# A change to a kernel

A Trainium2 kernel in raw Bass. Each change is traced through the code before it is run; then its result is given, and at the end why.

## The inputs

From the reference program:

~~~python
kernel_name = 'mk_seq_preln_d2_jaxref_r4_6d495f'
~~~

The reference program's inputs, by name, type and shape:

~~~text
L0_attn_hidden_states: float32 [8, 1024, 256]
L0_attn_Wq: float32 [256, 256]
L0_attn_bq: float32 [256]
L0_attn_Wk: float32 [256, 256]
L0_attn_bk: float32 [256]
L0_attn_Wv: float32 [256, 256]
L0_attn_bv: float32 [256]
L0_attn_Wo: float32 [256, 256]
L0_attn_bo: float32 [256]
L0_attn_rel_W: float32 [3, 512]
L0_attn_rel_b: float32 [3]
L0_attn_logical_bias: float32 [16, 3]
L0_attn_gate_W: float32 [16, 256]
L0_attn_gate_b: float32 [16]
L0_ffn_weight_fp8: float32 [256, 256]
L0_ffn_bias: float32 [256]
L0_ffn_input_scale: float32 [1]
L0_ffn_weight_scale: float32 [1]
L1_attn_ln1_w: float32 [256]
L1_attn_in_proj_w: float32 [1024, 256]
L1_attn_conv_w: float32 [512, 1, 4]
L1_attn_conv_b: float32 [512]
L1_attn_x_proj_w: float32 [48, 512]
L1_attn_dt_proj_w: float32 [512, 16]
L1_attn_dt_proj_b: float32 [512]
L1_attn_A_log: float32 [512, 16]
L1_attn_Dp: float32 [512]
L1_attn_out_proj_w: float32 [256, 512]
L1_attn_ln2_w: float32 [256]
L1_attn_fc_w: float32 [1024, 256]
L1_attn_proj_w: float32 [256, 1024]
L1_ffn_w_gate: int32 [768, 256]
L1_ffn_w_up: int32 [768, 256]
L1_ffn_w_down: int32 [256, 768]
~~~

## The kernel

This version passes the check below. Parts that the changes do not touch are left out, as marked.

~~~python
import concourse.bass as bass
from concourse import mybir
from concourse.alu_op_type import AluOpType as ALU
from contextlib import ExitStack
ACT = mybir.ActivationFunctionType
F32 = mybir.dt.float32
BF16 = mybir.dt.bfloat16
I32 = mybir.dt.int32
U32 = mybir.dt.uint32
P = 128
BIG = 3.0e38
LN_EPS = 1e-5
B, S, D = 8, 1024, 256
NT = S // P
TILES = B * NT
DC = D // P
H = 16
HD = D // H
HG = 4
# ... lines 20 to 25 stand in the diff
    eng.wait_ge(sem, value)
def alone(eng, sem, value, own):
    if isinstance(value, int) and value <= 0:
        return
    eng.wait_ge(sem, value)
    eng.sem_inc(own, 1)
def attention(nc, x_in, wqk, wvg, bqk, rows, ident_in, parts_d, x_out):
# ... lines 33 to 36 left out
    NPH, NDH = len(POOL_HEADS), len(DVE_HEADS)
    LAG = 2
    TINY, HUGE = 1e-15, 1e15
# ... lines 40 to 46 stand in the diff
        w_vg = sb("w_vg", [P, DC, D + H + 6])
        w_o = sb("w_o", [P, DC, D])
        w_dj = sb("w_dj", [P, DC, 2, P])
        b_qk = sb("b_qk", [P, 4])
        row = sb("row", [P, 2 * D + H + 3 + 3 * H])
        b_v, b_o = row[:, 0:D], row[:, D:2 * D]
        b_g = row[:, 2 * D:2 * D + H + 3]
        lbk = row[:, 2 * D + H + 3:2 * D + H + 3 + 3 * H].rearrange("p (k h) -> p k h", k=3)
# ... lines 55 to 61 stand in the diff
        rho = sb("rho", [P, H])
        csgn = sb("csgn", [P, H])
        cdT = sb("cdT", [P, DC])
        sgT = sb("sgT", [P, DC])
# ... lines 66 to 70 left out
        mhalf = sb("mhalf", [P, 1])
# ... lines 72 to 79 left out
        small = sb("small", [P, 2 * NT, H + 2])
        K6 = sb("K6", [KROWS, H, S], BF16)
        V = [sb(f"V{i}", [P, NT, H, 2 * HD]) for i in range(2)]
        Dj = sb("Dj", [P, 2, 2 * S])
        Q6 = [sb(f"Q6_{i}", [KROWS, H, P], BF16) for i in range(2)]
        R = [[sb(f"R{i}_{k}", [P, S]) for k in range(2)] for i in range(2)]
        RT = sb("RT", [P, S])
        R2 = sb("R2", [P, S])
# ... lines 88 to 99 stand in the diff
        ps_o = psum("ps_o", [P, HG, P])
        ps_m = psum("ps_m", [P, 4 * P])
        w_in = sem("w_in")
        w_ready = sem("w_ready")
        w_step = sem("w_step")
        x_in_s = sem("x_in_s")
        x_free = sem("x_free")
        ln_step = sem("ln_step")
        rstd_ok = sem("rstd_ok")
        pm = sem("pm")
        pm_free = sem("pm_free")
        om = sem("om")
        om_free = sem("om_free")
        hi_ok = sem("hi_ok")
        rem_ok = sem("rem_ok")
        mid_ok = sem("mid_ok")
        lo_ok = sem("lo_ok")
        parts_w = sem("parts_w")
        k6_in = sem("k6_in")
        q6_in = sem("q6_in")
        ge_ok = sem("ge_ok")
        gp_ok = sem("gp_ok")
        gate_ok = sem("gate_ok")
        kap_ok = sem("kap_ok")
        a12_ok = sem("a12_ok")
        v_ok = sem("v_ok")
        cur_ok = sem("cur_ok")
        rel_step = sem("rel_step")
        rel_d = sem("rel_d")
        rel_exp = sem("rel_exp")
        rel_sum = sem("rel_sum")
        rel_y0 = sem("rel_y0")
        rel_t = sem("rel_t")
        rel_y = sem("rel_y")
        p_ok = sem("p_ok")
# ... lines 135 to 138 left out
        eT_ok = sem("eT_ok")
        gT_ok = sem("gT_ok")
# ... lines 141 to 145 left out
        pv_ok = sem("pv_ok")
        o_ok = sem("o_ok")
        rinv_ok = sem("rinv_ok")
# ... lines 149 to 155 stand in the diff
        def pool_rem(pool, p):
            alone(pool, hi_ok, p + 1, pool_own)
            nc.gpsimd.tensor_tensor(qkf[:], qkf[:], parts[:, 0], ALU.subtract).then_inc(rem_ok, 1)
        def pool_lo(pool, p):
            alone(pool, mid_ok, p + 1, pool_own)
            nc.gpsimd.tensor_tensor(parts[:, 2], qkf[:], parts[:, 1], ALU.subtract).then_inc(lo_ok, 1)
        def pool_rel(pool, t, k, n):
            alone(pool, rel_step, 2 * t + 2, pool_own)
            d = Dj[:, n:n + 1, bass.ds(((t // NT) % 2) * S, S)].rearrange("p a s -> p (a s)")
            nc.gpsimd.tensor_tensor((R[k][1], R2)[n][:], d, RT[:], ALU.subtract).then_inc(rel_d, 1)
        def pool_sum(pool, t, k, n):
            if n == 0:
                alone(pool, rel_exp, 3 * t + 3, pool_own)
                nc.gpsimd.tensor_tensor(RT[:], R[k][0][:], R[k][1][:], ALU.add).then_inc(rel_sum, 1)
            else:
                alone(pool, rel_sum, 2 * t + 1, pool_own)
                nc.gpsimd.tensor_tensor(RT[:], RT[:], R2[:], ALU.add).then_inc(rel_sum, 1)
        def pool_t(pool, t):
            alone(pool, rel_y0, 2 * t + 2, pool_own)
            nc.gpsimd.tensor_tensor(RT[:], RT[:], R2[:], ALU.mult).then_inc(rel_t, 1)
        def pool_p(pool, t, k, n):
            if n == 0:
                alone(pool, rel_y, t + 1, pool_own)
            nc.gpsimd.tensor_tensor(R[k][n][:], R[k][n][:], R2[:], ALU.mult).then_inc(p_ok, 1)
        def pool_f(pool, t, k, h):
# ... lines 181 to 185 left out
            nc.gpsimd.tensor_scalar(r[:], R[k][1][:], rho[:, h:h + 1], 0.0, ALU.mult, ALU.add).then_inc(fp_step, 1)
            alone(pool, fp_step, i + 1, pool_own)
            nc.gpsimd.tensor_tensor(r[:], r[:], R[k][0][:], ALU.add).then_inc(fp_ok, 1)
        def pool_gT(pool, p):
            alone(pool, eT_ok, p + 1, pool_own)
            nc.gpsimd.tensor_scalar(eT[:], eT[:], HUGE, 1.0, ALU.min, ALU.add).then_inc(gT_ok, 1)
        def pool_ge(pool, p):
            alone(pool, ge_ok, p + 1, pool_own)
            nc.gpsimd.tensor_scalar(ge[:], ge[:], HUGE, 1.0, ALU.min, ALU.add).then_inc(gp_ok, 1)
        def pool_kappa(pool, p, par, ib):
            alone(pool, gate_ok, p + 1, pool_own)
            nc.gpsimd.tensor_tensor(small[:, bass.ds(par * NT + ib, 1), 0:H], cn[:].unsqueeze(1), gate[:].unsqueeze(1),
                                    ALU.mult).then_inc(kap_ok, 1)
# ... lines 199 to 201 left out
        def dve_ln(dve, p, k):
            wait(dve, x_in_s, 16 * p + 16)
            nc.vector.bn_stats(stats[:], xt[:, k, :]).then_inc(ln_step, 1)
            alone(dve, ln_step, 3 * p + 1, dve_own)
            nc.vector.bn_aggr(mv[:], stats[:]).then_inc(ln_step, 1)
            dve.wait_ge(ln_step, 3 * p + 2)
            nc.vector.tensor_scalar(ve[:], mv[:, 1:2], LN_EPS, None, ALU.add).then_inc(ln_step, 1)
        def dve_xn(dve, p, k):
            wait(dve, rstd_ok, p + 1)
            nc.vector.tensor_scalar(xn[:], xt[:, k, :], mv[:, 0:1], rstd[:, 0:1],
                                    ALU.subtract, ALU.mult).then_inc(x_free, 1)
        def dve_qk(dve, p):
# ... lines 214 to 221 left out
        def dve_v(dve, p, par, ib):
            wait(dve, pm, 4 * p + 4)
            nc.vector.tensor_tensor(V[par][:, bass.ds(ib, 1), :, 0:HD].rearrange("p o h d -> p (o h) d"),
                                    ps_m[:, 0:D].rearrange("p (h d) -> p h d", d=HD),
                                    b_v.rearrange("p (h d) -> p h d", d=HD), ALU.add).then_inc(v_ok, 1)
            wait(dve, a12_ok, p)
            nc.vector.tensor_tensor(zg[:], ps_m[:, D:D + H + 2], b_misc[:], ALU.add).then_inc(pm_free, 1)
        def dve_gate(dve, p):
            wait(dve, gp_ok, p + 1)
            nc.vector.reciprocal(gate[:], ge[:]).then_inc(gate_ok, 1)
# ... lines 232 to 274 left out
        def act_xT(act, p):
            wait(act, pm, 4 * p + 1)
            nc.scalar.copy(xnT[:].rearrange("p c t -> p (c t)"), ps_m[:, 0:D]).then_inc(pm_free, 1)
# ... lines 278 to 295 left out
        def act_hi(act, p):
            wait(act, parts_w, 16 * p + 16)
            wait(act, pm_free, 4 * p + 3 + 1)
            nc.scalar.copy(parts[:, 0], qkf[:]).then_inc(hi_ok, 1)
        def act_mid(act, p):
            wait(act, rem_ok, p + 1)
            nc.scalar.copy(parts[:, 1], qkf[:]).then_inc(mid_ok, 1)
        def act_gate(act, p, par, ib):
            wait(act, pm_free, 4 * p + 4 + 1)
            wait(act, gate_ok, p)
            nc.scalar.activation(ge[:], zg[:, 0:H], ACT.Exp, scale=-1.0).then_inc(ge_ok, 1)
            nc.scalar.copy(small[:, bass.ds(par * NT + ib, 1), H:H + 2], zg[:, H:H + 2].unsqueeze(1)).then_inc(a12_ok, 1)
# ... lines 308 to 342 left out
        def pe_xT(pe, p, o_done):
            wait(pe, x_free, p + 1 + 2)
            pe_m(pe, p, 0, o_done)
            for c in range(DC):
                last = nc.tensor.transpose(ps_m[:, c * P:(c + 1) * P], xn[:, c * P:(c + 1) * P], ident[:])
            last.then_inc(pm, 1)
# ... lines 349 to 357 left out
        def pe_d(pe, p, o_done):
            pe_m(pe, p, 1, o_done)
            for i in range(2):
                for c in range(DC):
                    nc.tensor.matmul(ps_m[:, i * P:(i + 1) * P], w_dj[:, c, i, :],
                                     xnT[:, c, :], start=(c == 0), stop=(c == DC - 1))
# ... lines 364 to 369 left out
        def pe_v(pe, p, o_done):
            pe_m(pe, p, 3, o_done)
            for c in range(DC):
                last = nc.tensor.matmul(ps_m[:, 0:D + H + 2], xnT[:, c, :], w_vg[:, c, 0:D + H + 2],
                                        start=(c == 0), stop=(c == DC - 1))
            last.then_inc(pm, 1)
# ... lines 376 to 408 left out
        def pe_oT(pe, o, p_done):
            wait(pe, o_ok, o + 1)
            wait(pe, pm_free, p_done + 1)
            wait(pe, om_free, 3 * o + 1)
# ... lines 413 to 415 left out
        def pe_aT(pe, o, p_done):
            wait(pe, pm_free, p_done + 1)
            wait(pe, om_free, 3 * o + 2)
# ... lines 419 to 421 left out
        def pe_wo(pe, o, p_done):
            wait(pe, pm_free, p_done + 1)
            wait(pe, om_free, 3 * o + 3)
# ... lines 425 to 428 left out
        parts_v = parts_d.rearrange("k (m p) t -> p k m t", p=P)
        def sp_x(sp, p, k):
            alone(sp, x_in_s, 16 * p, sp_own)
            alone(sp, x_free, p + 1, sp_own)
            sp.dma_start(xt[:, k, :], x_in[bass.ds((p % TILES) * P, P), :]).then_inc(x_in_s, 16)
        def sp_parts(sp, p):
            alone(sp, parts_w, 16 * p + 16, sp_own)
            alone(sp, lo_ok, p + 1, sp_own)
            sp.dma_start(parts_v[:, :, :, bass.ds((p % TILES) * P, P)], parts[:]).then_inc(parts_w, 16)
        def sp_keys(sp, b):
            alone(sp, parts_w, 16 * NT * (b + 1) + 16, sp_own)
            for g in range(HG):
                alone(sp, k6_in, 96 * (HG * b + g), sp_own)
                alone(sp, qk_ok, H * (NT * b - 1) + HG * g + HG, sp_own)
                for s, part in enumerate(K_PART):
# ... lines 444 to 449 stand in the diff
            for s, part in enumerate(Q_PART):
                sp.dma_start(Q6[k][HD * s:HD * s + HD, :, :],
                             parts_d[part, 0:D, bass.ds(t * P, P)].rearrange("(h d) t -> d h t", d=HD)
                             ).then_inc(q6_in, 16)
        def sp_xr(sp, o):
            alone(sp, st, 16 * o, sp_own)
            sp.dma_start(xr[:], x_in[bass.ds(o * P, P), :]).then_inc(xr_in, 16)
        def sp_out(sp, o):
            alone(sp, om_free, 3 * o + 4, sp_own)
# ... lines 459 to 465 stand in the diff
                        body(eng, first + k, k, par, k, True, True, True, before=par if k else 1 - par)
                with eng.Fori(1, NT // 2 - ends) as i:
                    for k in range(2):
                        body(eng, first + 2 * i + k, k, par, 2 * i + k, True, True, True, before=par)
# ... lines 470 to 478 stand in the diff
            pairs(0, 1, 0, 0)
            with eng.Fori(0, (B - 2) // 2) as j:
                for par in (1, 0):
                    b = 2 * j + (1 if par else 2)
# ... lines 483 to 485 left out
            with eng.Fori(1, NT // 2 - 1) as i:
                for k in range(2):
                    body(eng, (B - 1) * NT + 2 * i + k, k, 1, 2 * i + k, False, True, True, before=1)
            for k in range(2):
                body(eng, TILES - 2 + k, k, 1, NT - 2 + k, False, True, k == 0, before=1)
            finish(eng)
# ... lines 492 to 503 stand in the diff
                    sp_x(sp, t + AHEAD, 1 - k)
                if look:
# ... lines 506 to 512 left out
                if batch is not None:
                    sp_keys(sp, batch)
            def finish(sp):
                sp_out(sp, TILES - 2)
# ... lines 517 to 560 stand in the diff
                for n in range(2 * look):
                    pool_rel(pool, t + 1, 1 - k, n)
                if pro:
# ... lines 564 to 586 left out
            def finish(pool):
                pool_xrb(pool, TILES - 1)
            nc.gpsimd.memset(mhalf[:], -0.5)
            for v in V:
# ... lines 591 to 612 stand in the diff
                    if u + 1 < H:
                        dve_f(dve, t, k, u + 1)
                    dve_s(dve, t, k, u)
# ... lines 616 to 633 left out
                    if look and u == 15:
                        dve_f(dve, t + 1, 1 - k, 0)
            def finish(dve):
# ... lines 637 to 649 stand in the diff
                                        w_vg[:, :, rj:rj + 1].broadcast_to([P, DC, P]), ALU.subtract)
# ... lines 651 to 707 stand in the diff
                    if u >= LAG:
                        act_at(act, t, u - LAG)
                    elif post:
# ... lines 711 to 733 left out
            def finish(act):
                for u in range(H - LAG, H):
                    act_at(act, TILES - 1, u)
                act_aT(act, TILES - 2)
                act_o(act, TILES - 1)
# ... lines 739 to 758 stand in the diff
                if u % HG in THIRDS:
                    j = (u - 7) // HG if u % HG == 3 else u // HG - 2
                    if j >= 0:
# ... lines 762 to 796 left out
            def finish(pe):
# ... lines 798 to 801 left out
                pe_wo(pe, TILES - 2, 4 * TILES + 3)
                for u in (3, 4, 5):
                    pv_step(pe, TILES, 1, 1, True, u)
# ... lines 805 to 814 stand in the diff
def norm_stats(nc, dve, x, stats, mv, ve, step, base, own):
    for i in range(G):
        last = nc.vector.bn_stats(stats[:, i, :], x[:, i, :])
    last.then_inc(step, 1)
    alone(dve, step, base + 1, own)
    for i in range(G):
        last = nc.vector.bn_aggr(mv[:, i, :], stats[:, i, :])
    last.then_inc(step, 1)
    dve.wait_ge(step, base + 2)
    nc.vector.tensor_scalar(ve[:].unsqueeze(2), mv[:, :, 1:2], LN_EPS, None, ALU.add).then_inc(step, 1)
def norm_apply(nc, dve, out, x, mv, rstd):
    for i in range(G):
# ... lines 827 to 833 stand in the diff
    with ExitStack() as ctx:
        sb = lambda name, shape, dt=F32: ctx.enter_context(nc.sbuf_tensor(name, shape, dt))
        two = lambda name, shape, dt=F32: [sb(f"{name}{i}", shape, dt) for i in range(2)]
        sem = lambda name: ctx.enter_context(nc.semaphore(name))
        EPS2 = LN_EPS * LN_EPS
        ident = sb("b_ident", [P, P])
# ... lines 840 to 849 left out
        mhalf = sb("b_mhalf", [P, 2, G])
# ... lines 851 to 870 left out
        ps_t = [ctx.enter_context(nc.psum_tensor(f"b_ps_t{i}", [P, 2, DC, P], F32)) for i in range(2)]
# ... lines 872 to 874 left out
        w_in, w_ok = sem("b_w_in"), sem("b_w_ok")
        x_in_s, x_free = sem("b_x_in"), sem("b_x_free")
# ... lines 877 to 886 left out
        pool_own, dve_own, sp_own, act_own = (sem(f"b_{e}_own") for e in ("pool", "dve", "sp", "act"))
# ... lines 888 to 904 left out
        def _(sp):
# ... lines 906 to 926 left out
            def body(i, k, s0, s1, s2, s3, s4, s5):
# ... lines 928 to 963 left out
                if s3:
                    g = i - 2
                    alone(sp, st_bT, 16 * g + 32, sp_own)
                    alone(sp, btc_ok, g + 1, sp_own)
# ... lines 968 to 973 stand in the diff
            for done in (st_sz, st_xv, st_dT, st_bc, st_bT, st_dt, st_dx):
                sp.wait_ge(done, 16 * GROUPS + 32)
        @block.gpsimd
        def _(pool):
            nc.gpsimd.memset(mhalf[:], -0.5).then_inc(pool_own, 1)
            pool.wait_ge(pool_own, 1)
            pool.wait_ge(w_in, 16 * 10)
            def body(i, k, s0, s1, s2, s3, s4, s5):
                if s0:
                    alone(pool, a_step, 3 * (i + 1) + 3, pool_own)
                    nc.gpsimd.tensor_tensor(rstd[:], ve[:], mhalf[:, 0], ALU.pow).then_inc(ra_ok, 1)
                if s1:
                    alone(pool, b_step, 4 * i + 4, pool_own)
                    nc.gpsimd.tensor_tensor(rstd2[:], ve2[:], mhalf[:], ALU.pow).then_inc(rb_ok, 1)
            loop(pool, body)
        @block.vector
        def _(dve):
# ... lines 991 to 993 left out
            dve.wait_ge(w_in, 16 * 10)
            nc.vector.reciprocal(rs[:], sc[:, 0:1]).then_inc(w_ok, 1)
            nc.vector.tensor_scalar(w[:], w[:], sc[:, 1:2], None, ALU.mult).then_inc(w_ok, 1)
            dve.wait_ge(w_ok, 3)
            for done, n in ((y_free, 2), (c_ok, 4 * CH), (sx_ok, CH), (ar_ok, 2), (dx_ok, 4), (tt_ok, 8), (tx_ok, 8),
                            (i_free, 2), (t_free, 2)):
                dve.sem_inc(done, n)
            def sums(x, st, out, step, base):
                for j in range(G):
                    last = nc.vector.bn_stats(st[:, j, :], x[:, j, :])
                last.then_inc(step, 1)
# ... lines 1005 to 1007 left out
                last.then_inc(step, 1)
                dve.wait_ge(step, base + 2)
            def rate(g, k):
                dve.wait_ge(x_in_s, 16 * g + 16)
# ... lines 1012 to 1030 left out
            def add(g):
# ... lines 1032 to 1048 left out
            def convolve(g, k, m):
# ... lines 1050 to 1052 left out
                at = k * GT
# ... lines 1054 to 1059 left out
            def sizes(g, k, h):
                cut = slice(2 * h, 2 * h + 2)
# ... lines 1062 to 1288 left out
TAPS = 4
# ... lines 1290 to 1293 left out
HALF = 512
# ... lines 1295 to 1302 left out
def scans(nc, made, cols_d, ident_in, y_out):
    with ExitStack() as ctx:
        sb = lambda name, shape, dt=F32: ctx.enter_context(nc.sbuf_tensor(name, shape, dt))
        ring = lambda name, count, shape: [sb(f"{name}{i}", shape) for i in range(count)]
        sem = lambda name: ctx.enter_context(nc.semaphore(name))
        ROWS_N = (1, 5, 9, 13)
        ROWS_T = tuple(n for n in range(NS) if n not in ROWS_N)
        BY_VECTOR = ((1, 0), (5, 0), (9, 0), (9, 1), (13, 0))
        NBS, NCS, NDA, NSC, NHS, NHC = 2, 4, 4, 2, 4, 8
# ... lines 1312 to 1318 left out
        ident = sb("c_ident", [P, P])
# ... lines 1320 to 1329 left out
        pd = ctx.enter_context(nc.psum_tensor("c_pd", [P, 2, S], F32))
        ps_y = ctx.enter_context(nc.psum_tensor("c_ps_y", [P, 2, S], F32))
        w_in, w_ok = sem("c_w_in"), sem("c_w_ok")
# ... lines 1333 to 1339 left out
        pool_own, dve_own, act_own, sp_own = (sem(f"c_{e}_own") for e in ("pool", "dve", "act", "sp"))
        block = ctx.enter_context(nc.Block())
        def at(q, units, u, late=0):
# ... lines 1343 to 1592 left out
        sb = lambda name, shape, dt=F32: ctx.enter_context(nc.sbuf_tensor(name, shape, dt))
        sem = lambda name: ctx.enter_context(nc.semaphore(name))
        ident = sb("d_ident", [P, P])
# ... lines 1596 to 1603 left out
        mhalf = sb("d_mhalf", [P, G])
# ... lines 1605 to 1618 left out
        ps_t = [ctx.enter_context(nc.psum_tensor(f"d_ps_t{i}", [P, 2, DC, P], F32)) for i in range(2)]
# ... lines 1620 to 1622 left out
        w_in, w_rest, w_ok, in_s, in_free = sem("d_w_in"), sem("d_w_rest"), sem("d_w_ok"), sem("d_in"), sem("d_in_free")
# ... lines 1624 to 1626 left out
        step, r_ok, n_ok, s_ok, stored = sem("d_step"), sem("d_r_ok"), sem("d_n_ok"), sem("d_s_ok"), sem("d_stored")
        pool_own, dve_own, sp_own = (sem(f"d_{e}_own") for e in ("pool", "dve", "sp"))
# ... lines 1629 to 1857 left out
~~~

## The check

Each version is built for the chip and then run in the instruction-level simulator with its race detector on. The run must end, and the outputs must be finite and agree with the reference within bounds. A version can fail by a data race, a semaphore race, a deadlock, NaN or inf, wrong values, a read of memory that it has not written, or a refusal by the build. The simulator fills memory that was never written with NaN and refuses most reads of bytes that still belong to an earlier tile. The race detector takes semaphore waits and drains, with what follows from them, as order. Queue order serves between TensorE's matmuls and transposes, except in the row-tile case below; on another engine it does not order a compute instruction's write after an earlier compute instruction's read, whatever the distance. It also counts as data races, when nothing orders them, two engines on one PSUM bank and 32-partition quadrant, reads included; two matmuls from different row tiles of one tiling mode into one bank and quadrant; and two Pool instructions in which different Q7 cores both read or both write the same 16 partitions, the cores being counted from each operand's start partition. A wait on an engine's compute instruction covers its earlier compute instructions. Most reads of SBUF or PSUM bytes last written under another tensor's name are refused, padding included.

## Change 1, to the kernel above

~~~diff
--- before.py
+++ after.py
@@ -20,6 +20,7 @@
 Q_PART = [0, 0, 0, 1, 1, 2]
 K_PART = [0, 1, 2, 0, 1, 0]
 KROWS = HD * len(Q_PART)
+HELD = {}
 def wait(eng, sem, value):
     if isinstance(value, int) and value <= 0:
         return
@@ -40,7 +41,10 @@
     NAT = 2 * HG
     with ExitStack() as ctx:
         sb = lambda name, shape, dt=F32: ctx.enter_context(nc.sbuf_tensor(name, shape, dt))
-        sem = lambda name: ctx.enter_context(nc.semaphore(name))
+        HELD["done"] = []
+        def sem(name):
+            HELD["done"].append(ctx.enter_context(nc.semaphore(name)))
+            return HELD["done"][-1]
         psum = lambda name, shape: ctx.enter_context(nc.psum_tensor(name, shape, F32))
         ident = sb("ident", [P, P])
         w_qk = sb("w_qk", [P, DC, 2 * D])
@@ -55,7 +59,8 @@
         b_misc = sb("b_misc", [P, H + 2])
         w_gr = sb("w_gr", [P, DC, D])
         b_gT = sb("b_gT", [P, DC])
-        lbT = sb("lbT", [P, DC, 3])
+        lbT = sb("lbT", [P, 2, DC])
+        mask = sb("mask", [P, P // HD])
         cdiff = sb("cdiff", [P, 2, H])
         cn = sb("cn", [P, H])
         cinv = sb("cinv", [P, H])
@@ -88,12 +93,33 @@
         cur = [sb(f"cur{i}", [P, H + 2]) for i in range(2)]
         rows_sb = [sb(f"srow{i}", [P, S]) for i in range(NROW)]
         nmax = sb("nmax", [P, NROW])
-        AT = [sb(f"AT{i}", [P, NT, P]) for i in range(NAT)]
+        ATS = sb("AT", [P, NAT, NT, P])
+        AT = [ATS[:, i] for i in range(NAT)]
         O4 = sb("O4", [P, HG, P])
         rinv = sb("rinv", [P, H])
         attn = sb("attn", [P, D])
         attnT = O4[:, 0:DC, :]
         xr = sb("xr", [P, D])
+        def wide(t):
+            return t[:].rearrange("p (m t) -> p m t", m=DC)
+        at_flat = ATS[:].rearrange("p a n t -> p (a n t)")
+        GX = [rows_sb[i][:].rearrange("p (i d) -> p i d", d=D) for i in range(2)]
+        GXN = [rows_sb[2 + i][:].rearrange("p (i d) -> p i d", d=D) for i in range(2)]
+        GXT = [wide(rows_sb[4 + i]) for i in range(2)]
+        GE = [wide(rows_sb[6 + i]) for i in range(2)]
+        GQK = [[wide(R[1][0]), wide(R[1][1])],
+               [at_flat[:, 6144 + S * i:6144 + S * i + S].rearrange("p (m t) -> p m t", m=DC) for i in range(2)]]
+        GPARTS = at_flat[:, 0:6144].bitcast(BF16).rearrange("p (h k m t) -> p h k m t", h=4, k=3, m=DC)
+        g_small = (xr, attn)
+        def g_view(g, start, width):
+            return g_small[g][:, start:start + 4 * width].rearrange("p (i n) -> p i n", i=4)
+        GZ = [g_view(g, 0, H + 2) for g in range(2)]
+        GGE = [g_view(g, 72, H) for g in range(2)]
+        GGATE = [g_view(g, 136, H) for g in range(2)]
+        GSTATS = [g_view(g, 200, 6) for g in range(2)]
+        GMV = [g_view(g, 224, 2) for g in range(2)]
+        GVE = [g_small[g][:, 232:236] for g in range(2)]
+        GRSTD = [g_small[g][:, 236:240] for g in range(2)]
         ps_s = psum("ps_s", [P, S])
         ps_p = psum("ps_p", [P, S])
         ps_t = psum("ps_t", [P, 2, HG, P])
@@ -149,7 +175,136 @@
         xr_in = sem("xr_in")
         xrb_ok = sem("xrb_ok")
         st = sem("st")
+        g_in = [sem(f"g_in{i}") for i in range(2)]
+        g_ln, g_rs, g_xn, g_t, g_tc = sem("g_ln"), sem("g_rs"), sem("g_xn"), sem("g_t"), sem("g_tc")
+        g_d, g_dc, g_g, g_ec, g_e1 = sem("g_d"), sem("g_dc"), sem("g_g"), sem("g_ec"), sem("g_e1")
+        g_q, g_qc, g_k, g_kc = sem("g_q"), sem("g_qc"), sem("g_k"), sem("g_kc")
+        g_hi, g_rem, g_mid, g_lo, g_st = sem("g_hi"), sem("g_rem"), sem("g_mid"), sem("g_lo"), sem("g_st")
+        g_v, g_vc, g_ge, g_gate, g_k6 = sem("g_v"), sem("g_vc"), sem("g_ge"), sem("g_gate"), sem("g_k6")
         pool_own, dve_own, sp_own, act_own = (sem(f"{e}_own") for e in ("pool", "dve", "sp", "act"))
+        def pool_g_rstd(pool, g):
+            alone(pool, g_ln, 3 * g + 3, pool_own)
+            nc.gpsimd.tensor_tensor(GRSTD[g], GVE[g], mhalf[:].broadcast_to([P, 4]), ALU.pow).then_inc(g_rs, 1)
+        def dve_g_ln(dve, g):
+            dve.wait_ge(g_in[g], 16)
+            for i in range(4):
+                last = nc.vector.bn_stats(GSTATS[g][:, i, :], GX[g][:, i, :])
+            last.then_inc(g_ln, 1)
+            alone(dve, g_ln, 3 * g + 1, dve_own)
+            for i in range(4):
+                last = nc.vector.bn_aggr(GMV[g][:, i, :], GSTATS[g][:, i, :])
+            last.then_inc(g_ln, 1)
+            dve.wait_ge(g_ln, 3 * g + 2)
+            nc.vector.tensor_scalar(GVE[g].unsqueeze(2), GMV[g][:, :, 1:2], LN_EPS, None, ALU.add).then_inc(g_ln, 1)
+        def dve_g_xn(dve, g):
+            dve.wait_ge(g_rs, g + 1)
+            for i in range(4):
+                last = nc.vector.tensor_scalar(GXN[g][:, i, :], GX[g][:, i, :], GMV[g][:, i, 0:1], GRSTD[g][:, i:i + 1],
+                                               ALU.subtract, ALU.mult)
+            last.then_inc(g_xn, 1)
+        def dve_g_qk(dve, g):
+            dve.wait_ge(g_ec, g + 1)
+            nc.vector.tensor_scalar(GE[g], GE[g], HUGE, 1.0, ALU.min, ALU.add).then_inc(g_e1, 1)
+            dve.wait_ge(g_q, g + 1)
+            dve.wait_ge(g_e1, g + 1)
+            for m in range(DC):
+                last = nc.vector.scalar_tensor_tensor(GQK[g][0][:, m, :], ps_t[:, m].rearrange("p i t -> p (i t)"),
+                                                      b_qk[:, m:m + 1], GE[g][:, m, :], ALU.add, ALU.mult)
+            last.then_inc(g_qc, 1)
+            dve.wait_ge(g_k, g + 1)
+            nc.vector.tensor_tensor(GQK[g][1], wide(ps_p), b_qk[:, DC:2 * DC].unsqueeze(2).broadcast_to([P, DC, 4 * P]),
+                                    ALU.add).then_inc(g_kc, 1)
+        def dve_g_rem(dve, g, s):
+            dve.wait_ge(g_hi, 2 * g + s + 1)
+            nc.vector.tensor_tensor(GQK[g][s], GQK[g][s], GPARTS[:, 2 * g + s, 0], ALU.subtract).then_inc(g_rem, 1)
+        def dve_g_lo(dve, g, s):
+            dve.wait_ge(g_mid, 2 * g + s + 1)
+            nc.vector.tensor_tensor(GPARTS[:, 2 * g + s, 2], GQK[g][s], GPARTS[:, 2 * g + s, 1], ALU.subtract
+                                    ).then_inc(g_lo, 1)
+        def dve_g_v(dve, g, j):
+            dve.wait_ge(g_v, 2 * g + j + 1)
+            pair = ps_s[:].rearrange("p (i n) -> p i n", i=2)
+            at = 4 * g + 2 * j
+            nc.vector.tensor_tensor(V[0][:, at:at + 2, :, 0:HD], pair[:, :, 0:D].rearrange("p i (h d) -> p i h d", d=HD),
+                                    b_v.rearrange("p (h d) -> p h d", d=HD).unsqueeze(1).broadcast_to([P, 2, H, HD]),
+                                    ALU.add).then_inc(v_ok, 2)
+            nc.vector.tensor_tensor(GZ[g][:, 2 * j:2 * j + 2, :], pair[:, :, D:D + H + 2],
+                                    b_misc[:].unsqueeze(1).broadcast_to([P, 2, H + 2]), ALU.add).then_inc(g_vc, 1)
+        def dve_g_gate(dve, g):
+            dve.wait_ge(g_ge, g + 1)
+            nc.vector.tensor_scalar(GGE[g], GGE[g], HUGE, 1.0, ALU.min, ALU.add).then_inc(g_gate, 1)
+            dve.wait_ge(g_gate, 2 * g + 1)
+            nc.vector.reciprocal(GGATE[g], GGE[g]).then_inc(g_gate, 1)
+            dve.wait_ge(g_gate, 2 * g + 2)
+            nc.vector.tensor_tensor(small[:, 4 * g:4 * g + 4, 0:H], GGATE[g], cn[:].unsqueeze(1).broadcast_to([P, 4, H]),
+                                    ALU.mult).then_inc(kap_ok, 4)
+            nc.vector.tensor_copy(small[:, 4 * g:4 * g + 4, H:H + 2], GZ[g][:, :, H:H + 2]).then_inc(a12_ok, 4)
+        def act_g_t(act, g):
+            act.wait_ge(g_t, g + 1)
+            nc.scalar.copy(GXT[g], ps_t[:].rearrange("p c i t -> p c (i t)")).then_inc(g_tc, 1)
+        def act_g_d(act, g):
+            act.wait_ge(g_d, g + 1)
+            nc.scalar.copy(Dj[:, :, 4 * P * g:4 * P * g + 4 * P], wide(ps_p)).then_inc(g_dc, 1)
+        def act_g_e(act, g):
+            act.wait_ge(g_g, g + 1)
+            for m in range(DC):
+                last = nc.scalar.activation(GE[g][:, m, :], ps_s[:, 4 * P * m:4 * P * m + 4 * P], ACT.Exp, scale=-1.0,
+                                            bias=b_gT[:, m:m + 1])
+            last.then_inc(g_ec, 1)
+        def act_g_hi(act, g, s):
+            act.wait_ge((g_qc, g_kc)[s], g + 1)
+            nc.scalar.copy(GPARTS[:, 2 * g + s, 0], GQK[g][s]).then_inc(g_hi, 1)
+        def act_g_mid(act, g, s):
+            act.wait_ge(g_rem, 2 * g + s + 1)
+            nc.scalar.copy(GPARTS[:, 2 * g + s, 1], GQK[g][s]).then_inc(g_mid, 1)
+        def act_g_ge(act, g):
+            act.wait_ge(g_vc, 2 * g + 2)
+            nc.scalar.activation(GGE[g], GZ[g][:, :, 0:H], ACT.Exp, scale=-1.0).then_inc(g_ge, 1)
+        def pe_g_t(pe, g):
+            pe.wait_ge(g_xn, g + 1)
+            if g:
+                pe.wait_ge(g_qc, g)
+            for c in range(DC):
+                for i in range(4):
+                    last = nc.tensor.transpose(ps_t[:, c, i, :], GXN[g][:, i, c * P:(c + 1) * P], ident[:])
+            last.then_inc(g_t, 1)
+        def pe_g_rows(dst, w, g, m):
+            for c in range(DC):
+                last = nc.tensor.matmul(dst, w[:, c], GXT[g][:, c, :], start=(c == 0), stop=(c == DC - 1))
+            return last
+        def pe_g_d(pe, g):
+            pe.wait_ge(g_tc, g + 1)
+            if g:
+                pe.wait_ge(g_kc, g)
+            for i in range(2):
+                last = pe_g_rows(ps_p[:, 4 * P * i:4 * P * i + 4 * P], w_dj[:, :, i, :], g, i)
+            last.then_inc(g_d, 1)
+        def pe_g_g(pe, g):
+            if g:
+                pe.wait_ge(g_vc, 2 * g)
+            for m in range(DC):
+                last = pe_g_rows(ps_s[:, 4 * P * m:4 * P * m + 4 * P], w_gr[:, :, m * P:(m + 1) * P], g, m)
+            last.then_inc(g_g, 1)
+        def pe_g_q(pe, g):
+            for m in range(DC):
+                last = pe_g_rows(ps_t[:, m].rearrange("p i t -> p (i t)"), w_qk[:, :, m * P:(m + 1) * P], g, m)
+            last.then_inc(g_q, 1)
+        def pe_g_k(pe, g):
+            pe.wait_ge(g_dc, g + 1)
+            for m in range(DC):
+                last = pe_g_rows(ps_p[:, 4 * P * m:4 * P * m + 4 * P], w_qk[:, :, D + m * P:D + (m + 1) * P], g, m)
+            last.then_inc(g_k, 1)
+        def pe_g_v(pe, g, j):
+            if j == 0:
+                pe.wait_ge(g_ec, g + 1)
+            else:
+                pe.wait_ge(g_vc, 2 * g + 1)
+            for i in range(2):
+                at = (2 * j + i) * P
+                for c in range(DC):
+                    last = nc.tensor.matmul(ps_s[:, 4 * P * i:4 * P * i + D + H + 2], GXT[g][:, c, at:at + P],
+                                            w_vg[:, c, 0:D + H + 2], start=(c == 0), stop=(c == DC - 1))
+            last.then_inc(g_v, 1)
         def pool_rstd(pool, p):
             alone(pool, ln_step, 3 * p + 3, pool_own)
             nc.gpsimd.tensor_tensor(rstd[:], ve[:], mhalf[:], ALU.pow).then_inc(rstd_ok, 1)
@@ -444,6 +599,20 @@
                     sp.dma_start(K6[HD * s:HD * s + HD, HG * g:HG * g + HG, :],
                                  parts_d[part, D + g * HG * HD:D + (g + 1) * HG * HD, bass.ds(b * S, S)
                                          ].rearrange("(h d) t -> d h t", d=HD)).then_inc(k6_in, 16)
+        def sp_first_keys(sp, half):
+            cut = slice(4 * P * half, 4 * P * half + 4 * P)
+            for g in range(HG):
+                if half:
+                    alone(sp, k6_in, 96 * g, sp_own)
+                for s, part in enumerate(K_PART):
+                    sp.dma_start(K6[HD * s:HD * s + HD, HG * g:HG * g + HG, cut],
+                                 parts_d[part, D + g * HG * HD:D + (g + 1) * HG * HD, cut
+                                         ].rearrange("(h d) t -> d h t", d=HD)).then_inc(k6_in if half else g_k6, 16)
+        def sp_g_parts(sp, g, s):
+            alone(sp, g_lo, 2 * g + s + 1, sp_own)
+            for m in range(DC):
+                sp.dma_start(parts_v[:, :, DC * s + m, 4 * P * g:4 * P * g + 4 * P], GPARTS[:, 2 * g + s, :, m]
+                             ).then_inc(g_st, 16)
         def sp_q6(sp, t, k):
             alone(sp, q6_in, 96 * t, sp_own)
             alone(sp, qk_ok, H * (t - 1), sp_own)
@@ -459,7 +628,7 @@
             sp.dma_start(x_out[bass.ds(o * P, P), :], xr[:]).then_inc(st, 16)
         def followed(t, pro):
             return t > 0 and t <= (B - 1) * NT if isinstance(t, int) else pro
-        def run(eng, start, project, body, finish, ends=False):
+        def run(eng, start, body, finish, ends=False):
             def pairs(first, start_i, par, b):
                 if start_i == 0:
                     for k in range(2):
@@ -470,9 +639,6 @@
                 for k in range(2 * ends):
                     t = first + NT - 2 + k
                     body(eng, t, k, par, NT - 2 + k, True, True, True, before=par, **({"batch": b + 1} if k else {}))
-            with eng.Fori(0, NT // 2) as i:
-                for k in range(2):
-                    project(eng, 2 * i + k, k, 0, 2 * i + k)
             start(eng)
             for k in range(2):
                 body(eng, k, k, 0, k, True, k > 0, True, before=0)
@@ -492,12 +658,16 @@
         block = ctx.enter_context(nc.Block())
         @block.sync
         def _(sp):
-            def project(sp, p, k, par, ib):
-                sp_x(sp, p + 1, 1 - k)
-                sp_parts(sp, p)
             def start(sp):
-                sp_keys(sp, 0)
+                for s in range(2):
+                    sp_g_parts(sp, 0, s)
+                alone(sp, g_st, 64, sp_own)
                 sp_q6(sp, 0, 0)
+                sp_first_keys(sp, 0)
+                for s in range(2):
+                    sp_g_parts(sp, 1, s)
+                alone(sp, g_st, 128, sp_own)
+                sp_first_keys(sp, 1)
                 sp_parts(sp, NT)
             def body(sp, t, k, par, ib, pro, post, look, before, batch=None):
                 if pro:
@@ -517,44 +687,28 @@
                 sp_xr(sp, TILES - 1)
                 sp_out(sp, TILES - 1)
                 sp.wait_ge(st, 16 * TILES)
-            for dst, src in ((w_qk[:], wqk.rearrange("(c p) n -> p c n", p=P)),
-                             (w_vg[:], wvg[:, 0:D + H + 6].rearrange("(c p) n -> p c n", p=P)),
-                             (w_o[:], wvg[:, D + H + 6:].rearrange("(c p) n -> p c n", p=P)),
-                             (b_qk[:], bqk), (row[:], rows.partition_broadcast(P)), (ident[:], ident_in)):
-                sp.dma_start(dst, src).then_inc(w_in, 16)
-            HP = P // HD
-            for h in range(HP):
-                for m in range(DC):
-                    of = 2 * D + HP * m + h
-                    sp.dma_start(b_gT[HD * h:HD * h + HD, m:m + 1], rows[of:of + 1].partition_broadcast(HD)
-                                 ).then_inc(w_in, 16)
-                    for kind in (0, 2):
-                        of = 2 * D + H + 3 + H * kind + HP * m + h
-                        sp.dma_start(lbT[HD * h:HD * h + HD, m, kind:kind + 1], rows[of:of + 1].partition_broadcast(HD)
-                                     ).then_inc(w_in, 16)
-            sp.sem_inc(parts_w, 16)
-            sp_x(sp, 0, 0)
-            run(sp, start, project, body, finish, ends=True)
+            sp.sem_inc(parts_w, 16 * NT + 16)
+            sp.sem_inc(x_in_s, 16 * NT)
+            for g in range(2):
+                sp.dma_start(GX[g], x_in[4 * P * g:4 * P * g + 4 * P, :].rearrange("(i p) d -> p i d", p=P)
+                             ).then_inc(g_in[g], 16)
+                loads = (((row[:], rows.partition_broadcast(P)), (ident[:], ident_in),
+                          (w_vg[:], wvg[:, 0:D + H + 6].rearrange("(c p) n -> p c n", p=P)), (b_qk[:], bqk)),
+                         ((w_qk[:], wqk.rearrange("(c p) n -> p c n", p=P)),
+                          (w_o[:], wvg[:, D + H + 6:].rearrange("(c p) n -> p c n", p=P))))[g]
+                for dst, src in loads:
+                    sp.dma_start(dst, src).then_inc(w_in, 16)
+            sp_x(sp, NT, 0)
+            run(sp, start, body, finish, ends=True)
         @block.gpsimd
         def _(pool):
-            def project(pool, p, k, par, ib):
-                front(pool, p)
-                pool_ge(pool, p)
-                pool_kappa(pool, p, par, ib)
-            def front(pool, p):
-                pool_rstd(pool, p)
-                pool_gT(pool, p)
-                pool_rem(pool, p)
-                pool_lo(pool, p)
             def start(pool):
-                front(pool, NT)
-                pool_rel(pool, 0, 0, 0)
-                pool_rel(pool, 0, 0, 1)
-                pool_sum(pool, 0, 0, 0)
-                pool_sum(pool, 0, 0, 1)
-                pool_t(pool, 0)
-                pool_p(pool, 0, 0, 0)
-                pool_p(pool, 0, 0, 1)
+                pool_g_rstd(pool, 0)
+                pool_rstd(pool, NT)
+                pool_g_rstd(pool, 1)
+                pool_gT(pool, NT)
+                pool_rem(pool, NT)
+                pool_lo(pool, NT)
                 pool_f(pool, 0, 0, 1)
             def body(pool, t, k, par, ib, pro, post, look, before):
                 pool_f(pool, t, k, 4)
@@ -591,22 +745,54 @@
                 nc.gpsimd.memset(v[:, :, :, HD + 1:2 * HD], 0.0)
                 nc.gpsimd.memset(v[:, :, :, HD:HD + 1], 1.0).then_inc(v_ok, 1)
             pool.wait_ge(v_ok, 2)
-            run(pool, start, project, body, finish)
+            run(pool, start, body, finish)
         @block.vector
         def _(dve):
-            def front(dve, p, k):
-                dve_ln(dve, p, k)
-                dve_xn(dve, p, k)
-                dve_qk(dve, p)
-            def project(dve, p, k, par, ib):
-                front(dve, p, k)
-                dve_v(dve, p, par, ib)
-                dve_gate(dve, p)
+            def first_rel(dve, n):
+                dve.wait_ge(rel_step, 2)
+                nc.vector.tensor_tensor((R[0][1], R2)[n][:], Dj[:, n, 0:S], RT[:], ALU.subtract).then_inc(rel_d, 1)
+            def first_sum(dve, n):
+                if n == 0:
+                    dve.wait_ge(rel_exp, 3)
+                    nc.vector.tensor_tensor(RT[:], R[0][0][:], R[0][1][:], ALU.add).then_inc(rel_sum, 1)
+                else:
+                    dve.wait_ge(rel_sum, 1)
+                    nc.vector.tensor_tensor(RT[:], RT[:], R2[:], ALU.add).then_inc(rel_sum, 1)
+            def first_t(dve):
+                dve.wait_ge(rel_y0, 2)
+                nc.vector.tensor_tensor(RT[:], RT[:], R2[:], ALU.mult).then_inc(rel_t, 1)
+            def first_p(dve, n):
+                dve.wait_ge(rel_y, 1)
+                nc.vector.tensor_tensor(R[0][n][:], R[0][n][:], R2[:], ALU.mult).then_inc(p_ok, 1)
             def start(dve):
-                front(dve, NT, 0)
+                dve_g_qk(dve, 0)
+                for s in range(2):
+                    dve_g_rem(dve, 0, s)
+                for s in range(2):
+                    dve_g_lo(dve, 0, s)
+                for j in range(2):
+                    dve_g_v(dve, 0, j)
+                dve_g_gate(dve, 0)
+                dve.wait_ge(g_dc, 2)
                 for step in range(2):
                     dve_rel(dve, 0, 0, step)
+                for n in range(2):
+                    first_rel(dve, n)
+                dve_g_qk(dve, 1)
+                dve_g_rem(dve, 1, 0)
+                first_sum(dve, 0)
+                dve_g_rem(dve, 1, 1)
+                first_sum(dve, 1)
+                for s in range(2):
+                    dve_g_lo(dve, 1, s)
+                for j in range(2):
+                    dve_g_v(dve, 1, j)
+                first_t(dve)
                 dve_y(dve, 0)
+                first_p(dve, 1)
+                first_p(dve, 0)
+                dve_qk(dve, NT)
+                dve_g_gate(dve, 1)
                 dve_f(dve, 0, 0, 0)
             def body(dve, t, k, par, ib, pro, post, look, before):
                 for u in range(H):
@@ -637,13 +823,20 @@
                 dve_out(dve, TILES - 2)
                 dve_norm(dve, TILES - 1)
                 dve_out(dve, TILES - 1)
-            dve.wait_ge(w_in, 16 * (6 + 3 * P // HD * DC))
-            nc.vector.tensor_scalar(w_qk[:, :, 0:D], w_qk[:, :, 0:D], -1.0 / HD ** 0.5, None, ALU.mult)
-            nc.vector.tensor_scalar(b_qk[:, 0:DC], b_qk[:, 0:DC], -1.0 / HD ** 0.5, None, ALU.mult)
-            nc.vector.tensor_scalar(b_gT[:], b_gT[:], -1.0, None, ALU.mult)
+            for done, n in ((x_free, NT + 2), (ln_step, 3 * NT), (rstd_ok, NT), (pm, 4 * NT), (pm_free, 4 * NT + 1),
+                            (om_free, 1), (eT_ok, NT), (gT_ok, NT), (hi_ok, NT), (rem_ok, NT), (mid_ok, NT), (lo_ok, NT),
+                            (ge_ok, NT), (gp_ok, NT), (gate_ok, NT)):
+                dve.sem_inc(done, n)
+            dve_g_ln(dve, 0)
+            dve.wait_ge(w_in, 16 * 6)
+            HP = P // HD
+            by_head = lambda t: t.rearrange("p (m h) -> p m h", h=HP)
+            def chain(step, at):
+                step.then_inc(w_step, 1)
+                dve.wait_ge(w_step, at)
             nc.vector.tensor_copy(w_gr[:].rearrange("p c (h d) -> p c h d", d=HD),
                                   w_vg[:, :, D:D + H].unsqueeze(3).broadcast_to([P, DC, H, HD]))
-            nc.vector.tensor_tensor(cdT[:], lbT[:, :, 0], lbT[:, :, 2], ALU.subtract)
+            nc.vector.reduce_sum(mask[:], ident[:].rearrange("p (h d) -> p h d", d=HD), axis=mybir.AxisListType.X)
             ri, rj = D + H, D + H + 3
             for i in range(2):
                 nc.vector.tensor_tensor(w_dj[:, :, i, :], w_vg[:, :, rj + 1 + i:rj + 2 + i].broadcast_to([P, DC, P]),
@@ -651,57 +844,75 @@
                 nc.vector.tensor_tensor(b_misc[:, H + i:H + i + 1], b_g[:, H + 1 + i:H + 2 + i], b_g[:, H:H + 1],
                                         ALU.subtract)
                 nc.vector.tensor_tensor(cdiff[:, i, :], lbk[:, i, :], lbk[:, 2, :], ALU.subtract)
-            nc.vector.tensor_copy(b_misc[:, 0:H], b_g[:, 0:H]).then_inc(w_step, 1)
-            dve.wait_ge(w_step, 1)
-            nc.vector.tensor_tensor(rinv[:, 0:DC], w_vg[:, :, ri + 1], w_vg[:, :, ri], ALU.subtract)
-            nc.vector.tensor_tensor(rinv[:, DC:2 * DC], w_vg[:, :, ri + 2], w_vg[:, :, ri], ALU.subtract
-                                    ).then_inc(w_step, 1)
-            dve.wait_ge(w_step, 2)
-            nc.vector.tensor_copy(w_vg[:, :, ri], rinv[:, 0:DC])
-            nc.vector.tensor_copy(w_vg[:, :, ri + 1], rinv[:, DC:2 * DC])
-            def chain(step, at):
-                step.then_inc(w_step, 1)
-                dve.wait_ge(w_step, at)
+            chain(nc.vector.tensor_copy(b_misc[:, 0:H], b_g[:, 0:H]), 1)
+            dve_g_xn(dve, 0)
+            spread = mask[:].unsqueeze(1).broadcast_to([P, DC, HP])
+            nc.vector.tensor_tensor(by_head(rinv[:]), by_head(b_g[:, 0:H]), spread, ALU.mult)
+            for kk in range(2):
+                nc.vector.tensor_tensor(by_head(O4[:, 0, kk * H:(kk + 1) * H]), by_head(lbk[:, 2 * kk, :]), spread, ALU.mult)
+            nc.vector.tensor_tensor(O4[:, 1, 0:DC], w_vg[:, :, ri + 1], w_vg[:, :, ri], ALU.subtract)
+            chain(nc.vector.tensor_tensor(O4[:, 1, DC:2 * DC], w_vg[:, :, ri + 2], w_vg[:, :, ri], ALU.subtract), 2)
+            nc.vector.reduce_sum(b_gT[:], by_head(rinv[:]), axis=mybir.AxisListType.X)
+            nc.vector.reduce_sum(lbT[:], O4[:, 0, 0:2 * H].rearrange("p (k m h) -> p k m h", k=2, m=DC),
+                                 axis=mybir.AxisListType.X)
+            nc.vector.tensor_copy(w_vg[:, :, ri], O4[:, 1, 0:DC])
+            chain(nc.vector.tensor_copy(w_vg[:, :, ri + 1], O4[:, 1, DC:2 * DC]), 3)
+            nc.vector.tensor_scalar(b_gT[:], b_gT[:], -1.0, None, ALU.mult).then_inc(w_ready, 1)
+            dve_ln(dve, NT, 0)
+            nc.vector.tensor_scalar(w_qk[:, :, 0:D], w_qk[:, :, 0:D], -1.0 / HD ** 0.5, None, ALU.mult)
+            nc.vector.tensor_scalar(b_qk[:, 0:DC], b_qk[:, 0:DC], -1.0 / HD ** 0.5, None, ALU.mult)
+            chain(nc.vector.tensor_tensor(cdT[:], lbT[:, 0, :], lbT[:, 1, :], ALU.subtract), 4)
             for i, (c, sgn, inv) in enumerate(((cdiff[:, 0, :], csgn, cn), (cdT[:], sgT, cdT))):
-                at = 3 + 4 * i
+                at = 5 + 4 * i
                 chain(nc.vector.tensor_scalar(sgn[:], c, 0.0, 2.0, ALU.is_ge, ALU.mult), at)
                 chain(nc.vector.tensor_scalar(sgn[:], sgn[:], 1.0, None, ALU.subtract), at + 1)
                 chain(nc.vector.tensor_tensor(inv[:], c, sgn[:], ALU.mult), at + 2)
                 chain(nc.vector.scalar_tensor_tensor(inv[:], inv[:], TINY, sgn[:], ALU.max, ALU.mult), at + 3)
             nc.vector.reciprocal(cinv[:], cn[:])
-            chain(nc.vector.reciprocal(sgT[:], cdT[:]), 11)
+            chain(nc.vector.reciprocal(sgT[:], cdT[:]), 13)
             nc.vector.tensor_tensor(rho[:], cdiff[:, 1, :], cinv[:], ALU.mult)
             nc.vector.tensor_tensor(b_qk[:, 0:DC], b_qk[:, 0:DC], sgT[:], ALU.mult)
             nc.vector.tensor_tensor(w_qk[:, :, 0:D].rearrange("p c (h d) -> p c h d", d=HD),
                                     w_qk[:, :, 0:D].rearrange("p c (h d) -> p c h d", d=HD),
                                     cinv[:].unsqueeze(1).unsqueeze(3).broadcast_to([P, DC, H, HD]), ALU.mult
                                     ).then_inc(w_ready, 1)
-            dve.wait_ge(w_ready, 1)
-            dve.sem_inc(x_free, 2)
-            dve.sem_inc(pm_free, 1)
-            dve.sem_inc(om_free, 1)
-            run(dve, start, project, body, finish)
+            dve_xn(dve, NT, 0)
+            dve_g_ln(dve, 1)
+            dve_g_xn(dve, 1)
+            dve.wait_ge(w_ready, 2)
+            run(dve, start, body, finish)
         @block.scalar
         def _(act):
-            def front(act, p):
-                act_xT(act, p)
-                act_d(act, p)
-                act_hi(act, p)
-                act_mid(act, p)
-            def project(act, p, k, par, ib):
-                act_xT(act, p)
-                act_d(act, p)
-                act_hi(act, p)
-                act_gate(act, p, par, ib)
-                act_mid(act, p)
             def start(act):
-                front(act, NT)
+                act.wait_ge(w_ready, 1)
+                act_g_t(act, 0)
+                act_xT(act, NT)
+                act_g_d(act, 0)
+                act_g_e(act, 0)
+                act_d(act, NT)
+                for s in range(2):
+                    act_g_hi(act, 0, s)
+                act_g_t(act, 1)
+                for s in range(2):
+                    act_g_mid(act, 0, s)
+                act_g_ge(act, 0)
+                act_g_d(act, 1)
                 for t in range(2):
                     act_cur(act, t, t)
-                for step in range(3):
-                    act_rel(act, 0, 0, step)
+                act_g_e(act, 1)
+                act_rel(act, 0, 0, 0)
+                act_rel(act, 0, 0, 1)
+                act_rel(act, 0, 0, 2)
+                for s in range(2):
+                    act_g_hi(act, 1, s)
+                for s in range(2):
+                    act_g_mid(act, 1, s)
                 act_y0(act, 0)
                 act_p(act, 0, 0)
+                act_hi(act, NT)
+                act_g_ge(act, 1)
+                act_mid(act, NT)
+                act.wait_ge(g_st, 16 * 8)
             def body(act, t, k, par, ib, pro, post, look, before):
                 for u in range(H):
                     act_e(act, t, u)
@@ -739,20 +950,34 @@
                 act_aT(act, TILES - 1)
             act.preload_act_table_set("natural_log_exp_and_others")
             act.sem_inc(at_ok, 2)
-            run(act, start, project, body, finish)
+            run(act, start, body, finish)
         @block.tensor
         def _(pe):
-            def front(pe, p):
-                pe_xT(pe, p, 0)
-                pe_d(pe, p, 0)
+            def start(pe):
+                pe_g_t(pe, 0)
+                pe_xT(pe, NT, 0)
+                pe.wait_ge(w_ready, 1)
+                pe_g_d(pe, 0)
+                pe_g_g(pe, 0)
+                pe_d(pe, NT, 0)
                 pe_g(pe)
+                pe.wait_ge(w_ready, 2)
+                pe_g_q(pe, 0)
+                pe_g_k(pe, 0)
+                pe_g_t(pe, 1)
+                for j in range(2):
+                    pe_g_v(pe, 0, j)
+                pe_g_d(pe, 1)
+                pe_g_g(pe, 1)
+                pe_g_q(pe, 1)
+                pe_g_k(pe, 1)
+                for j in range(2):
+                    pe_g_v(pe, 1, j)
                 for half in range(2):
-                    pe_qk_proj(pe, p, 0, half)
-            def project(pe, p, k, par, ib):
-                front(pe, p)
-                pe_v(pe, p, 0)
-            def start(pe):
-                front(pe, NT)
+                    pe_qk_proj(pe, NT, 0, half)
+                pe.wait_ge(g_k6, 16 * 24)
+                pe.wait_ge(g_qc, 2)
+                pe.wait_ge(g_vc, 4)
                 pe_s(pe, 0, 0, 0)
             THIRDS = {3: range(0, 3), 0: range(3, 6), 1: range(6, 8)}
             def pv_step(pe, t, par, before, post, u):
@@ -805,10 +1030,10 @@
                 pe_oT(pe, TILES - 1, 4 * TILES + 3)
                 pe_aT(pe, TILES - 1, 4 * TILES + 3)
                 pe_wo(pe, TILES - 1, 4 * TILES + 3)
-            pe.wait_ge(w_ready, 1)
+            pe.wait_ge(w_in, 16 * 6)
             pe.sem_inc(t_ok, 2 * NROW)
             pe.sem_inc(pv_ok, 2)
-            run(pe, start, project, body, finish)
+            run(pe, start, body, finish)
 G = 4
 GROUPS = TILES // G
 GT = G * P
@@ -827,7 +1052,6 @@
         last = nc.vector.tensor_scalar(out[:, i, :], x[:, i, :], mv[:, i, 0:1], rstd[:, i:i + 1],
                                                ALU.subtract, ALU.mult)
     return last
-HELD = {}
 def fp8_layer(nc, x_in, w8, scales, col, bias, ident_in, x_out, xc_out, xl_out):
     HELD["fp8"] = (x_in, w8, scales, col, bias, ident_in, x_out, xc_out)
 def front(nc, x_in, w8, scales, col, bias, ident_in, x_out, xc_out, w_in_d, w_x_d, w_dt_d, cols_d, made):
@@ -968,6 +1192,8 @@
                     sp.dma_start(by_token(made["bT"], g), bT[k][:]).then_inc(st_bT, 16)
             load(0, 0)
             load(1, 1)
+            for used in HELD["done"]:
+                sp.sem_clear(used)
             loop(sp, body)
             for done in (st_x2, st_xc):
                 sp.wait_ge(done, 16 * GROUPS + 16)
~~~

### Trace

1. Hunks in order.
- `HELD` moves up; `sem` becomes a recorder into `HELD["done"]`.
- `lbT` becomes [P,2,DC]; `mask` [P,8] is new. `AT` becomes views of one `ATS`.
- Aliases: `GX/GXN/GXT/GE` on `rows_sb` 0..7, `GQK[0]` on `R[1]`, `GQK[1]` and `GPARTS` on `ATS`, small views on `xr`/`attn`.
- 26 g_ semaphores and grouped helpers use ps_t, ps_p, ps_s.
- `sp_first_keys` and `sp_g_parts` are new; `project` is gone from `run`.
- The starts of SP, Pool, Vector, Scalar and Tensor are rewritten; the biases come from `mask`.
- Vector pre-increments the old counters.
- The later `front` clears the attention semaphores.

2. Alias sizes. `ATS` holds 8·8·128 = 8192 words. `GPARTS` takes 6144 words = 12288 bf16 = 4·3·2·512, and `GQK[1]` takes 6144..8191. Small views end at 72, 136, 200, 224, 232, 236 and 240, within 256. `GX` is 4·256 = 1024 = S. Everything fits and nothing overlaps.

3. Setup arithmetic. `mask` sums 16-wide blocks of the identity, so mask[p,h]=1 for p//16=h. `by_head` splits H=16 into m=2, h=8, and the reduction picks entry 8m+p//16, the old `HP * m + h`. `lbT` kinds 0 and 2 become indices 0 and 1, and `cdT` subtracts those. Chain numbers are 1,2,3,4, then 5..8, 9..12, 13: consecutive. The `w_vg[:, :, ri]` write follows chain 2, which covers the old reads. `w_in` gets 4+2 = 6 loads, and Vector and Tensor wait 96.

4. Pre-increments. `pm` is 32, `pm_free` 33, `x_free` 10, `x_in_s` 128, `parts_w` 144. For p=8: `dve_ln` needs x_in_s 144 (128 + its DMA); `pe_xT` needs x_free 11 (10 + `dve_xn`); `act_xT` needs pm 33; `sp_parts(NT)` needs 144. The next `sp_x(9)` needs x_free 10 and loads the other, unused slot. `sp_keys` for batch 1 needs parts_w 272 = 144 + 8·16. These match.

5. Could Pool's `pool.wait_ge(v_ok, 2)` now be met by Vector's `then_inc(v_ok, 2)`? `dve_g_v` waits g_v, which depends on g_xn, on g_rs, on `pool_g_rstd`, and that comes after the wait on Pool. Closed by the `dve.wait_ge(g_rs, g + 1)` line.

6. PSUM.
- ps_t: transposes 0, copied (g_tc 1); q 0 follows that wait in `pe_g_d`; transposes 1 wait g_qc 1; q 1 follows g_tc 2.
- ps_p: d 0, then k 0 waits g_dc 1, d 1 waits g_kc 1, k 1 waits g_dc 2.
- ps_s: g 0, v(0,0) waits g_ec 1, v(0,1) waits g_vc 1, g 1 waits g_vc 2, v(1,0) waits g_ec 2, v(1,1) waits g_vc 3.
- Body entry waits g_qc 2 and g_vc 4 but not g_kc 2. On Vector `dve_g_v(1)` comes after `dve_g_qk(1)`, and a wait covers earlier instructions of that engine, so ps_p is free too.
Each output row group starts at a multiple of 512 words, one bank, as the Trainium skill's one-matmul-one-bank rule requires.

7. Circular waits. Tensor's `pe_xT(NT)` needs `dve_xn(NT)`, which needs only Pool's rstd and setup. Scalar reaches `act_cur` with kap_ok 4 and a12_ok 4 from `dve_g_gate(0)`, and that needs `act_g_ge(0)`, earlier on Scalar. Vector waits g_dc 2 from `act_g_d(1)`, before `act_cur`. `dve_g_qk(1)` needs `act_g_e(1)`, after `act_cur`. `dve_g_rem(1,0)` needs `act_g_hi(1,0)`, after the three `act_rel` steps, and Vector has already issued both `first_rel`. `act_y0` needs the two sums, which precede `dve_g_lo(1)`. `dve_qk(NT)` precedes `act_hi(NT)`'s need, and `act_g_ge(1)` needs only g_vc 4. No cycle shows.

8. Row reuse. `pool_f(0,0,1)` may overwrite row 1 = `GX[1]`; its waits are left out, but it reads `R[0]`, so it has to follow `first_p`. On Vector `first_p` comes after `dve_g_v(1)`, which waited on Tensor's last reads of `GXT[1]`. Scalar's `GE` writes precede g_ec, waited too. `R[1][1]` is next written through `pool_rel(1)`, on rel_step 4 from Vector's body, and `dve_g_lo(0)` had waited on Scalar's `g_mid`.

9. DMA sides. Group 0 sends 4 stores, g_st 64, before `sp_q6(0)` and the half-0 keys; group 1 brings 128 before half 1. Half 0 shares g_k6 over 24 loads and is waited only at 384, the full total that the Trainium skill demands. k6_in reaches 384 in steps of 96. `act.wait_ge(g_st, 16 * 8)` holds Scalar's `AT` writes until the `GPARTS` stores land. `sp_xr(0)` has no effective st wait, but SP first passes `sp_parts(NT)`: lo_ok 9 follows `act_mid(NT)`, after `act_hi(NT)`, after `dve_qk(NT)`, after `dve_g_gate(0)`, the last reader of `xr`.

10. `first_p(dve, 1)` now precedes `first_p(dve, 0)`; Pool issued 0 then 1. Would a reader that waits for one p_ok take the wrong half? `act_p`, `dve_f` and the head of `pool_f` are left out. The visible body of `pool_f` uses both halves, so it needs both counts. For `act_p` the page cannot settle it.

11. Vector's same-engine dependencies. `GE` in place waits g_e1; `GGE` then `GGATE` wait g_gate 1 and 2; the second sum waits rel_sum 1; `dve_g_lo` waits g_mid, which follows g_rem. The new 4-D `V` operand has three free dims, as the old `w_qk` times `cinv` instruction does.

12. `sp.sem_clear(used)` in `front`. Could it race with attention's waits, or hit a semaphore now named `b_...`, since `load` has already started? Attention's stack and Block have closed by then, and SP ended with st 16·TILES. The lines showing the boundary and the reuse of released numbers are not printed. About 26 more semaphores against the 256 on the core, of which some are reserved, suggest numbers come round later in the kernel, which a clear here would serve. No printed line shows a collision.

13. Weighing: no printed line yields a certain fault. The riskiest new access is the `ATS` overlay under `GPARTS`, closed by `act.wait_ge(g_st, 16 * 8)`; the remaining doubts are the clear and the swapped `first_p` order. The forecast is a pass.

Verdict before the run: it passes the check (chance of passing: 71 in 100).

### Result

The version passed the check. It also gave the right result on a Trainium2 chip.

## Why change 1 passed

A near version failed with a semaphore race:

~~~text
SemaphoreRace: PE (I-13424) waits for semaphore $116 k6_in >= 96, which can be met by SP (I-117) (incremented it to 16), SP (I-118) (incremented it to 32), SP (I-119) (incremented it to 48), SP (I-120) (incremented it to 64), SP (I-121) (incremented it to 80), SP (I-122) (incremented it to 96) and also by SP (I-122) (incremented it to 96), SP (I-123) (incremented it to 112), SP (I-124) (incremented it to 128), SP (I-125) (incremented it to 144), SP (I-126) (incremented it to 160), SP (I-127) (incremented it to 176): on hardware the wait may pass after either.
~~~

From that version to this one:

~~~diff
--- before.py
+++ after.py
@@ -21,4 +21,5 @@
 K_PART = [0, 1, 2, 0, 1, 0]
 KROWS = HD * len(Q_PART)
+HELD = {}
 def wait(eng, sem, value):
     if isinstance(value, int) and value <= 0:
@@ -41,5 +42,8 @@
     with ExitStack() as ctx:
         sb = lambda name, shape, dt=F32: ctx.enter_context(nc.sbuf_tensor(name, shape, dt))
-        sem = lambda name: ctx.enter_context(nc.semaphore(name))
+        HELD["done"] = []
+        def sem(name):
+            HELD["done"].append(ctx.enter_context(nc.semaphore(name)))
+            return HELD["done"][-1]
         psum = lambda name, shape: ctx.enter_context(nc.psum_tensor(name, shape, F32))
         ident = sb("ident", [P, P])
@@ -599,4 +603,6 @@
             cut = slice(4 * P * half, 4 * P * half + 4 * P)
             for g in range(HG):
+                if half:
+                    alone(sp, k6_in, 96 * g, sp_own)
                 for s, part in enumerate(K_PART):
                     sp.dma_start(K6[HD * s:HD * s + HD, HG * g:HG * g + HG, cut],
@@ -1047,5 +1053,4 @@
                                                ALU.subtract, ALU.mult)
     return last
-HELD = {}
 def fp8_layer(nc, x_in, w8, scales, col, bias, ident_in, x_out, xc_out, xl_out):
     HELD["fp8"] = (x_in, w8, scales, col, bias, ident_in, x_out, xc_out)
@@ -1188,4 +1193,6 @@
             load(0, 0)
             load(1, 1)
+            for used in HELD["done"]:
+                sp.sem_clear(used)
             loop(sp, body)
             for done in (st_x2, st_xc):
~~~

The place most easily broken is the count on `k6_in`. `sp_first_keys(sp, 1)` issues four groups of six loads, each adding 16, so group g brings the count from 96·g to 96·(g+1). The message shows Tensor waiting for 96, the first group's total; its other waits on that count are not printed.

The line that keeps it right is `alone(sp, k6_in, 96 * g, sp_own)` under `if half:`. No load of group g starts until the earlier groups have brought the full 96·g, so only the first six loads can meet a wait for 96.

The near version lacks that line. Its message lists SP (I-117) to (I-122) as one way to meet the wait and SP (I-122) to (I-127) as another, "on hardware the wait may pass after either". Loads of the next group could then fill the count while the first group's keys are still landing. The DMA page of the Trainium skill gives the same rule: DMAs in flight together on one semaphore can satisfy a wait before the earlier one has fully landed.

Half 0 needs no such gating, because its 24 loads go to `g_k6`, waited once at the full total, `pe.wait_ge(g_k6, 16 * 24)`.

The two versions also differ in the `HELD` recorder and `sp.sem_clear(used)`; the message concerns neither.

The trace in hindsight. Step 9 decided it: "k6_in reaches 384 in steps of 96" is the property whose loss the near version shows, though the step quotes no gating line for that count and the last step ranks the `ATS` overlay as riskiest instead. Recounted: 6·16 = 96, four groups 384; `g_k6` 24·16 = 384; `g_st` 8·16 = 128.

Step 7's "before `act_cur`", "after the three `act_rel` steps" and step 4's `pm` 32, `pm_free` 33, parts_w 272 agree with the code.

Steps 8, 10 and 12 rested on left-out lines: `pool_f`'s waits, the readers of `p_ok`, the boundary before `front`. The pass settles the swapped `first_p` order and the `sem_clear` doubt for the check, and the chip run gave the right result.

To carry over. When several groups of DMAs add to one semaphore that a consumer waits on group by group, check that each group's loads are issued only after the earlier groups' full count or after the consumer's wait for it, or that the only wait is for the whole total.
